# A change to a kernel

A Trainium2 kernel in Tile for eight cores. Each change is traced through the code before it is run; then its result is given, and at the end why.

## The inputs

From the reference program:

~~~python
kernel_name = 'mk_seq_postln_d1_jaxref_r4_ce2c85'
~~~

The reference program's inputs, by name, type and shape, before any split over the cores:

~~~text
L0_attn_x: bfloat16 [1, 4096, 256]
L0_attn_W_in: bfloat16 [1024, 256]
L0_attn_W_conv: bfloat16 [512, 1, 4]
L0_attn_b_conv: bfloat16 [512]
L0_attn_W_dt: bfloat16 [512, 512]
L0_attn_b_dt: bfloat16 [512]
L0_attn_W_B: bfloat16 [16, 512]
L0_attn_W_C: bfloat16 [16, 512]
L0_attn_A_log: bfloat16 [512, 16]
L0_attn_W_out: bfloat16 [256, 512]
L0_ffn_router_weight: bfloat16 [32, 256]
L0_ffn_e_score_bias: bfloat16 [32]
L0_ffn_gate_up_proj: bfloat16 [32, 256, 256]
L0_ffn_down_proj: bfloat16 [32, 256, 128]
L0_ffn_shared_gate_w: bfloat16 [256, 256]
L0_ffn_shared_up_w: bfloat16 [256, 256]
L0_ffn_shared_down_w: bfloat16 [256, 256]
~~~

## The kernel

This version passes the check below. Lines that stand in the diff are not repeated here, as marked.

~~~python
import numpy as np
from concourse import mybir
import concourse.bass as bass
F = mybir.dt.float32
B = mybir.dt.bfloat16
ALU = mybir.AluOpType
# ... lines 7 to 40 stand in the diff
        tc.sbuf_pool(name="w", bufs=1) as wp,
        tc.sbuf_pool(name="st", bufs=2) as st,
# ... lines 43 to 103 stand in the diff
            if ev[0] % 2:
                V.tensor_copy(dst, src)
            else:
# ... lines 107 to 136 stand in the diff
            for c2 in range(2):
                for o in range(4):
# ... lines 139 to 161 stand in the diff
            for b2 in range(2):
                ps = pm.tile([128, 2, 256], F, name="xi_ps", tag="mm")
# ... lines 164 to 173 stand in the diff
                for q, xi in enumerate((xi_hi, xi_lo)):
                    for k in range(4):
                        P.matmul(ca[:, b, :], dg[:, b, k, :], xi[:, b, k:k + 128], start=False, stop=(q == 1 and k == 3))
            th = fr.tile([128, 4, 128], F, name="th")
            S.activation(th[:], ca[:], AF.Tanh, scale=0.5)
            u2 = fr.tile([128, 4, 128], F, name="u2")
            V.scalar_tensor_tensor(u2[:], th[:], 1.0, ca[:], ALU.add, ALU.mult)
# ... lines 181 to 314 stand in the diff
            mv = bk.tile([128, 2], F, name="bmv")
            V.bn_aggr(mv[:], stt[:])
            ve = bk.tile([128, 1], F, name="ve")
            V.tensor_scalar(ve[:], mv[:, 1:2], 1e-5, None, ALU.add)
# ... lines 319 to 332 stand in the diff
                for b in range(4):
                    P.matmul(op[:], gg[:, b, :], woutT[:, b, :], start=(n == 0), stop=(n == 7))
                    n += 1
            r = bk.tile([128, 256], F, name="r")
# ... lines 337 to 342 stand in the diff
            xth = bk.tile([128, 2, 128], B, name="xth")
            xtl = bk.tile([128, 2, 128], B, name="xtl")
            S.copy(xth[:], xtp[:])
            V.tensor_tensor(xtl[:], xtp[:], xth[:], ALU.subtract)
            lg = pm.tile([128, 32], F, name="lg", tag="mm")
            n = 0
            for xx in (xth, xtl):
# ... lines 350 to 355 stand in the diff
            V.tensor_scalar(nmx[:], mx[:], -1.0, None, ALU.mult)
            pe_ = bk.tile([128, 32], F, name="pe_")
            sm = bk.tile([128, 1], F, name="sm")
            S.activation(pe_[:], lg[:], AF.Exp, bias=nmx[:], accum_out=sm[:])
            rc = bk.tile([128, 1], F, name="rc")
            V.reciprocal(rc[:], sm[:])
            pn = bk.tile([128, 32], F, name="pn")
            V.tensor_scalar(pn[:], pe_[:], rc[:], None, ALU.mult)
            co = bk.tile([128, 32], F, name="co")
            V.tensor_tensor(co[:], pn[:], ebias[:], ALU.add)
            t8 = bk.tile([128, 8], F, name="t8")
            V.max(t8[:], co[:])
            ws = bk.tile([128, 32], F, name="ws")
            wsum = bk.tile([128, 1], F, name="wsum")
            V.scalar_tensor_tensor(ws[:], co[:], t8[:, 5:6], pn[:], ALU.is_ge, ALU.mult, accum_out=wsum[:])
            V.tensor_scalar(wsum[:], wsum[:], 1e-12, None, ALU.max)
            rw = bk.tile([128, 1], F, name="rw")
            V.reciprocal(rw[:], wsum[:])
            wb = bk.tile([128, 32], B, name="wb")
            V.tensor_scalar(wb[:], ws[:], rw[:], 0.5, ALU.mult, ALU.mult)
            wtp = pm.tile([32, 128], B, name="wtp", tag="mm")
# ... lines 377 to 431 stand in the diff
~~~

## The check

Each version is built for the chip and then run in the instruction-level simulator with its race detector on. The run must end, and the outputs must be finite and agree with the reference within bounds. A version can fail by a data race, a semaphore race, a deadlock, NaN or inf, wrong values, a read of memory that it has not written, or a refusal by the build. The simulator fills memory that was never written with NaN and refuses most reads of bytes that still belong to an earlier tile. Tile gives a tile its slot at its first write; tiles of one tag take their slots in the order in which the code first writes them, while other ready work may be reordered; a deadlock over slots is found when the kernel is built. The race detector takes semaphore waits and drains, with what follows from them, as order. Queue order serves between TensorE's matmuls and transposes, except in the row-tile case below; on another engine it does not order a compute instruction's write after an earlier compute instruction's read, whatever the distance. It also counts as data races, when nothing orders them, two engines on one PSUM bank and 32-partition quadrant, reads included; two matmuls from different row tiles of one tiling mode into one bank and quadrant; and two Pool instructions in which different Q7 cores both read or both write the same 16 partitions, the cores being counted from each operand's start partition. A wait on an engine's compute instruction covers its earlier compute instructions. Most reads of SBUF or PSUM bytes last written under another tensor's name are refused, padding included.

## Change 1, to the kernel above

~~~diff
--- before.py
+++ after.py
@@ -7,34 +7,40 @@
 AF = mybir.ActivationFunctionType
 GROUPS = [list(range(8))]
 NJ = 4
+ALL = ("core_a", "core_b", "hbm")
 def input_shard_spec():
-    return {}
+    return {"L0_ffn_gate_up_proj": (ALL, None, None), "L0_ffn_down_proj": (ALL, None, None)}
 def _consts():
     k = np.arange(128)
     ident = np.eye(128, dtype=np.float32)
-    m = np.arange(128)
-    sel = np.zeros((128, 8, 128), np.float32)
-    for g in range(8):
-        sel[:, g, :] = (k[:, None] % 64) == (8 * g + m[None, :] // 16)
-    selbc = np.zeros((128, 2, 128), np.float32)
-    selbc[:64, 0, :] = (k[:64, None] % 32) == (m[None, :] % 16)
-    selbc[:64, 1, :] = (k[:64, None] % 32) == (16 + m[None, :] % 16)
     ysel = np.zeros((128, 8, 64), np.float32)
     for g in range(8):
         ysel[:, g, :] = (8 * g + k[:, None] // 16) == np.arange(64)[None, :]
-    cb = np.concatenate([sel.reshape(128, -1), selbc.reshape(128, -1)], 1)
-    mask = np.ones((8, 12), np.float32)
-    mask[0, 0:3] = 0.0
-    return ident, cb, ysel.reshape(128, -1), mask
+    mask = np.ones((8, NJ), np.float32)
+    mask[0, 0] = 0.0
+    return ident, ysel.reshape(128, -1), mask
+def _weave(main, sides):
+    live = [[g, at, rate, 0.0] for g, at, rate in sides]
+    for i, _ in enumerate(main):
+        for s in live:
+            if i >= s[1] and s[0] is not None:
+                s[3] += s[2]
+                while s[3] >= 1.0 and s[0] is not None:
+                    s[3] -= 1.0
+                    if next(s[0], "end") == "end":
+                        s[0] = None
+    for s in live:
+        if s[0] is not None:
+            for _ in s[0]:
+                pass
 def kernel(tc, ins, outs):
     nc = tc.nc
     V, G, S, P, Y = nc.vector, nc.gpsimd, nc.scalar, nc.tensor, nc.sync
     I = {k.replace("L0_", ""): v for k, v in ins.items()}
     x = I["attn_x"]
     out = outs[0]
-    ident_c, cb_c, ysel_c, mask_c = _consts()
+    ident_c, ysel_c, mask_c = _consts()
     ident_d = nc.inline_tensor(ident_c, name="c_ident")
-    cb_d = nc.inline_tensor(cb_c, name="c_cb")
     ysel_d = nc.inline_tensor(ysel_c, name="c_ysel")
     mask_d = nc.inline_tensor(mask_c, name="c_mask")
     with (
@@ -43,61 +49,46 @@
         tc.sbuf_pool(name="fr", bufs=1) as fr,
         tc.sbuf_pool(name="sc", bufs=3) as sc,
         tc.sbuf_pool(name="bk", bufs=1) as bk,
-        tc.psum_pool(name="pbc", bufs=2) as pbc,
         tc.psum_pool(name="py", bufs=1) as py,
-        tc.psum_pool(name="pm", bufs=2) as pm,
-        tc.psum_pool(name="pa", bufs=1) as pa,
+        tc.psum_pool(name="pm", bufs=4) as pm,
+        tc.psum_pool(name="pa", bufs=2) as pa,
     ):
+        identf = wp.tile([128, 128], F, name="identf")
+        S.dma_start(out=identf[:], in_=ident_d[:])
+        win_n = st.tile([128, 4, 256], B, name="win_n", tag="gn", bufs=2)
+        wi = I["attn_W_in"][:, :].rearrange("(c p) h -> p c h", p=128)
+        S.dma_start(out=win_n[:], in_=wi[:, 0:4])
         pid = Y.partition_id()
         xn = wp.tile([128, NJ, 256], B, name="xn")
         x4 = x[0].rearrange("(j r p) h -> r p j h", j=NJ, r=8)
-        xh = wp.tile([12, 256], B, name="xh")
         Y.dma_start(out=xn[:], in_=x4[bass.ds(pid, 1)].rearrange("a p j h -> (a p) j h"))
+        xh = wp.tile([NJ, 3, 256], B, name="xh")
         xf = x[0]
-        prev = ((pid + 7) % 8) * 128 + 125
-        Y.dma_start(out=xh[0:3, :], in_=xf[bass.ds(prev, 3), :])
-        for j in range(1, NJ):
-            Y.dma_start(out=xh[3 * j:3 * j + 3, :], in_=xf[bass.ds(pid * 128 + (1024 * j - 3), 3), :])
-        mk = wp.tile([12, 1], F, name="mk")
+        xm = xf.rearrange("(m i) h -> m i h", i=128)[:, 125:128, :]
+        Y.dma_start(out=xh[1:NJ], in_=xm[bass.ds(pid + 7, 3, 8)])
+        Y.dma_start(out=xh[0:1], in_=xf[bass.ds(((pid + 7) % 8) * 128 + 125, 3), :].unsqueeze(0))
+        mk = wp.tile([NJ, 1], F, name="mk")
         Y.dma_start(out=mk[:], in_=mask_d[bass.ds(pid, 1), :].rearrange("a p -> p a"))
-        ident = wp.tile([128, 128], B, name="ident")
-        G.dma_start(out=ident[:], in_=ident_d[:])
-        identf = wp.tile([128, 128], F, name="identf")
-        S.dma_start(out=identf[:], in_=ident_d[:])
-        win_n = st.tile([128, 8, 256], B, name="win_n", tag="gn", bufs=3)
-        S.dma_start(out=win_n[:], in_=I["attn_W_in"][:, :].rearrange("(c p) h -> p c h", p=128))
         wconv = wp.tile([128, 4, 4], B, name="wconv")
         S.dma_start(out=wconv[:], in_=I["attn_W_conv"][:, 0, :].rearrange("(b p) k -> p b k", p=128))
-        wdt_n = st.tile([128, 4, 512], B, name="wdt_n", tag="gn", bufs=3)
+        wdt_n = st.tile([128, 4, 512], B, name="wdt_n", tag="gn4", bufs=1)
         S.dma_start(out=wdt_n[:], in_=I["attn_W_dt"][:, :].rearrange("(c p) h -> p c h", p=128))
-        wbc_n = st.tile([64, 512], B, name="wbc_n", bufs=1)
-        for q in range(2):
-            Y.dma_start(out=wbc_n[32 * q:32 * q + 16, :], in_=I["attn_W_B"][:, :])
-            Y.dma_start(out=wbc_n[32 * q + 16:32 * q + 32, :], in_=I["attn_W_C"][:, :])
         brow = wp.tile([1, 2, 512], B, name="brow")
         Y.dma_start(out=brow[:, 0, :], in_=I["attn_b_conv"][:].unsqueeze(0))
         Y.dma_start(out=brow[:, 1, :], in_=I["attn_b_dt"][:].unsqueeze(0))
-        cb = wp.tile([128, 10, 128], B, name="cb")
-        G.dma_start(out=cb[:], in_=cb_d[:, :].rearrange("p (a m) -> p a m", m=128))
-        alog = wp.tile([128, 8], B, name="alog")
-        al = I["attn_A_log"][:, :].rearrange("(b s a d) n -> s d n b a", b=4, s=8, a=2)
-        for b_ in range(4):
-            for a_ in range(2):
-                Y.dma_start(out=alog[:, 2 * b_ + a_:2 * b_ + a_ + 1],
-                            in_=al[bass.ds(pid, 1), :, :, b_, a_].rearrange("s d n -> (s d n)").unsqueeze(1))
+        wbc_n = st.tile([32, 512], B, name="wbc_n", bufs=1)
+        Y.dma_start(out=wbc_n[0:16, :], in_=I["attn_W_B"][:, :])
+        Y.dma_start(out=wbc_n[16:32, :], in_=I["attn_W_C"][:, :])
+        alog = wp.tile([8, 128], B, name="alog")
+        al = I["attn_A_log"][:, :].flatten().rearrange("(b s a q) -> s b a q", b=4, s=8, a=2)
+        for a_ in range(2):
+            Y.dma_start(out=alog[4 * a_:4 * a_ + 4, :], in_=al[bass.ds(pid, 1), :, a_, :].rearrange("s b q -> (s b) q"))
+        winz_n = st.tile([128, 4, 256], B, name="winz_n", tag="gn", bufs=2)
+        Y.dma_start(out=winz_n[:], in_=wi[:, 4:8])
         ysel = wp.tile([128, 8, 64], F, name="ysel")
         S.dma_start(out=ysel[:], in_=ysel_d[:, :].rearrange("p (a m) -> p a m", m=64))
-        wout_n = st.tile([128, 2, 512], B, name="wout_n", tag="dn", bufs=3)
-        Y.dma_start(out=wout_n[:], in_=I["attn_W_out"][:, :].rearrange("(c p) h -> p c h", p=128))
-        rt_n = st.tile([32, 256], B, name="rt_n", bufs=1)
-        Y.dma_start(out=rt_n[:], in_=I["ffn_router_weight"][:, :])
-        ebias_b = wp.tile([128, 32], B, name="ebias_b")
-        Y.dma_start(out=ebias_b[:], in_=I["ffn_e_score_bias"][:].partition_broadcast(128))
-        sg_n = st.tile([128, 2, 2, 256], B, name="sg_n", tag="dn", bufs=3)
-        Y.dma_start(out=sg_n[:, 0], in_=I["ffn_shared_gate_w"][:, :].rearrange("(c p) h -> p c h", p=128))
-        Y.dma_start(out=sg_n[:, 1], in_=I["ffn_shared_up_w"][:, :].rearrange("(c p) h -> p c h", p=128))
-        sd_n = st.tile([128, 2, 256], B, name="sd_n", bufs=1)
-        Y.dma_start(out=sd_n[:], in_=I["ffn_shared_down_w"][:, :].rearrange("(c p) h -> p c h", p=128))
+        ident = wp.tile([128, 128], B, name="ident")
+        V.tensor_copy(ident[:], identf[:])
         ev = [0]
         def evac(dst, src):
             ev[0] += 1
@@ -107,30 +98,33 @@
                 S.copy(dst, src)
         def tbank():
             return pm.tile([128, 8, 128], B, name="tb", tag="mm")
-        winT = wp.tile([128, 2, 1024], B, name="winT")
-        for k in range(2):
-            t = tbank()
-            for c in range(8):
-                P.transpose(t[:, c, :], win_n[:, c, 128 * k:128 * k + 128], ident[:])
-            evac(winT[:, k, :].rearrange("p (c m) -> p c m", c=8), t[:])
+        winT = wp.tile([128, 2, 2, 512], B, name="winT")
+        def prep_win(half, src):
+            t = tbank()
+            for k in range(2):
+                for c in range(4):
+                    P.transpose(t[:, 4 * k + c, :], src[:, c, 128 * k:128 * k + 128], ident[:])
+            evac(winT[:, half].rearrange("p k (c m) -> p (k c) m", c=4), t[:])
         xT = wp.tile([128, 2, NJ, 131], B, name="xT")
         t = tbank()
         for j in range(NJ):
             for k in range(2):
                 P.transpose(t[:, 4 * k + j, :], xn[:, j, 128 * k:128 * k + 128], ident[:])
         evac(xT[:, :, :, 3:131], t[:].rearrange("p (k j) m -> p k j m", k=2))
-        xhm = wp.tile([12, 256], B, name="xhm")
+        prep_win(0, win_n)
+        xhm = wp.tile([NJ, 3, 256], B, name="xhm")
         V.tensor_scalar(xhm[:], xh[:], mk[:], None, ALU.mult)
         t = tbank()
         for k in range(2):
-            P.transpose(t[:, k, 0:12], xhm[:, 128 * k:128 * k + 128], ident[0:12, 0:12])
-        evac(xT[:, :, :, 0:3], t[:, 0:2, 0:12].rearrange("p k (j m) -> p k j m", j=NJ))
+            for i in range(3):
+                P.transpose(t[:, 3 * k + i, 0:NJ], xhm[:, i, 128 * k:128 * k + 128], ident[0:NJ, 0:NJ])
+        evac(xT[:, :, :, 0:3], t[:, 0:6, 0:NJ].rearrange("p (k i) j -> p k j i", k=2))
         wcf = wp.tile([128, 4, 4], F, name="wcf")
         V.tensor_copy(wcf[:], wconv[:])
         dg = wp.tile([128, 4, 4, 128], B, name="dg")
         for b in range(4):
             for k in range(4):
-                V.tensor_scalar(dg[:, b, k, :], ident[:], wcf[:, b, k:k + 1], None, ALU.mult)
+                (V if k < 2 else G).tensor_scalar(dg[:, b, k, :], ident[:], wcf[:, b, k:k + 1], None, ALU.mult)
         wdtT = wp.tile([128, 4, 512], B, name="wdtT")
         for cc in range(2):
             t = tbank()
@@ -139,23 +133,25 @@
                     ci = 2 * cc + c2
                     P.transpose(t[:, 4 * c2 + o, :], wdt_n[:, o, 128 * ci:128 * ci + 128], ident[:])
             evac(wdtT[:, 2 * cc:2 * cc + 2, :].rearrange("p c (o m) -> p (c o) m", o=4), t[:])
-        wbcT = wp.tile([128, 4, 64], B, name="wbcT")
+        wbcT = wp.tile([128, 4, 2, 8, 16], B, name="wbcT")
         t = tbank()
         for c in range(4):
-            P.transpose(t[:, c, 0:64], wbc_n[:, 128 * c:128 * c + 128], ident[0:64, 0:64])
-        evac(wbcT[:], t[:, 0:4, 0:64])
+            P.transpose(t[:, c, 0:32], wbc_n[:, 128 * c:128 * c + 128], ident[0:32, 0:32])
+        for i in range(2):
+            (V.tensor_copy if i else S.copy)(wbcT[:, :, i], t[:, 0:4, 16 * i:16 * i + 16].unsqueeze(2).to_broadcast([128, 4, 8, 16]))
         brow2 = wp.tile([1, 512], B, name="brow2")
         V.tensor_scalar(brow2[:], brow[:, 1, :], 2.0, None, ALU.mult)
         ones1 = wp.tile([1, 128], B, name="ones1")
         V.memset(ones1[:], 1.0)
-        aneg = wp.tile([128, 8], F, name="aneg")
-        S.activation(aneg[:], alog[:], AF.Exp)
-        V.tensor_scalar(aneg[:], aneg[:], -1.0, None, ALU.mult)
-        ebias = wp.tile([128, 32], F, name="ebias")
-        V.tensor_copy(ebias[:], ebias_b[:])
         mhalf = wp.tile([128, 1], F, name="mhalf")
         V.memset(mhalf[:], -0.5)
-        recvs, bcs, szs = [], [], []
+        aneg = wp.tile([128, 8], F, name="aneg")
+        t = tbank()
+        P.transpose(t[:, 0, 0:8], alog[:], ident[0:8, 0:8])
+        S.activation(aneg[:], t[:, 0, 0:8], AF.Exp)
+        V.tensor_scalar(aneg[:], aneg[:], -1.0, None, ALU.mult)
+        prep_win(1, winz_n)
+        recvs, bcs = [], []
         def front(j):
             xi_hi = fr.tile([128, 4, 131], B, name="xi_hi")
             xi_lo = fr.tile([128, 4, 131], B, name="xi_lo")
@@ -164,10 +160,11 @@
                 for b in range(2):
                     bb = 2 * b2 + b
                     for k in range(2):
-                        P.matmul(ps[:, b, 0:131], winT[:, k, 128 * bb:128 * bb + 128], xT[:, k, j, :],
+                        P.matmul(ps[:, b, 0:131], winT[:, 0, k, 128 * bb:128 * bb + 128], xT[:, k, j, :],
                                  start=(k == 0), stop=(k == 1))
                 S.copy(xi_hi[:, 2 * b2:2 * b2 + 2, :], ps[:, :, 0:131])
                 V.tensor_tensor(xi_lo[:, 2 * b2:2 * b2 + 2, :], ps[:, :, 0:131], xi_hi[:, 2 * b2:2 * b2 + 2, :], ALU.subtract)
+            yield
             ca = pm.tile([128, 4, 128], F, name="ca", tag="mm")
             for b in range(4):
                 P.matmul(ca[:, b, :], brow[:, 0, 128 * b:128 * b + 128], ones1[:], start=True, stop=False)
@@ -181,134 +178,138 @@
             uh = fr.tile([128, 4, 128], B, name="uh")
             ul = fr.tile([128, 4, 128], B, name="ul")
             V.tensor_copy(uh[:], u2[:])
-            G.tensor_tensor(ul[:], u2[:], uh[:], ALU.subtract)
+            V.tensor_tensor(ul[:], u2[:], uh[:], ALU.subtract)
+            yield
             dtp = pm.tile([128, 4, 128], F, name="dtp", tag="mm")
             for b in range(4):
                 P.matmul(dtp[:, b, :], brow2[:, 128 * b:128 * b + 128], ones1[:], start=True, stop=False)
                 for q, uu in enumerate((uh, ul)):
                     for c in range(4):
                         P.matmul(dtp[:, b, :], wdtT[:, c, 128 * b:128 * b + 128], uu[:, c, :], start=False, stop=(q == 1 and c == 3))
-            bcp = pm.tile([64, 128], F, name="bcp", tag="mm")
-            for q, uu in enumerate((uh, ul)):
-                for c in range(4):
-                    P.matmul(bcp[:], wbcT[:, c, :], uu[:, c, :], start=(q == 0 and c == 0), stop=(q == 1 and c == 3))
-            bch = fr.tile([64, 128], B, name="bch")
-            bcm = fr.tile([64, 128], B, name="bcm", bufs=2)
-            S.copy(bch[:], bcp[:])
-            V.tensor_copy(bcm[0:32, :], bch[0:32, :])
-            V.tensor_tensor(bcm[32:64, :], bcp[32:64, :], bch[32:64, :], ALU.subtract)
-            dt = fr.tile([128, 4, 128], F, name="dt")
-            S.activation(dt[:], dtp[:], AF.Softplus, scale=0.5)
-            w = fr.tile([128, 4, 128], F, name="w")
-            V.scalar_tensor_tensor(w[:], u2[:], 0.125, dt[:], ALU.mult, ALU.mult)
-            pay = fr.tile([128, 2, 4, 2, 128], B, name="pay", bufs=1)
-            S.copy(pay[:, 0, :, 0, :], dt[:])
-            V.tensor_copy(pay[:, 0, :, 1, :], w[:])
-            G.tensor_tensor(pay[:, 1, :, 0, :], dt[:], pay[:, 0, :, 0, :], ALU.subtract)
-            G.tensor_tensor(pay[:, 1, :, 1, :], w[:], pay[:, 0, :, 1, :], ALU.subtract)
-            recv = fr.tile([128, 8, 256], B, name="recv", bufs=2)
-            bce = fr.tile([64, 8, 128], B, name="bce", bufs=2)
+            bcp = pm.tile([128, 2, 128], F, name="bcp", tag="mm")
+            for i in range(2):
+                for q, uu in enumerate((uh, ul)):
+                    for c in range(4):
+                        P.matmul(bcp[:, i, :], wbcT[:, c, i].rearrange("p d n -> p (d n)"), uu[:, c, :], start=(q == 0 and c == 0), stop=(q == 1 and c == 3))
+            pay = fr.tile([128, 4, 2, 128], F, name="pay")
+            S.activation(pay[:, :, 0, :], dtp[:], AF.Softplus, scale=0.5)
+            V.scalar_tensor_tensor(pay[:, :, 1, :], u2[:], 0.125, pay[:, :, 0, :], ALU.mult, ALU.mult)
+            bcm = fr.tile([128, 2, 128], F, name="bcm")
+            S.copy(bcm[:], bcp[:])
+            recv = fr.tile([64, 8, 256], F, name="recv", bufs=2)
+            bce = fr.tile([128, 8, 256], F, name="bce", bufs=2)
             with tc.collective(replica_groups=GROUPS, shared_outs=[recv[:], bce[:]], sems=2) as cc:
                 s0, s1 = cc.sems
-                n1 = cc.remote_dma_broadcast_einops(bce[:], bcm[:], remote_sem=s1, repeat="R p f -> S p R f")
                 n0 = cc.remote_dma_broadcast_einops(
-                    recv[:], pay[:].rearrange("p q b k f -> p q b (k f)"), remote_sem=s0,
-                    rearrange="R (S p) q b f -> S (q b p) R f")
+                    recv[:], pay[:].rearrange("p b k f -> p b (k f)"), remote_sem=s0,
+                    rearrange="R (S p) b f -> S (b p) R f")
+                n1 = cc.remote_dma_broadcast_einops(bce[:], bcm[:].rearrange("p i f -> p (i f)"), remote_sem=s1, repeat="R p f -> S p R f")
+                cc.wait_inc(s0, n0, acquire=[recv[:]])
                 cc.wait_inc(s1, n1, acquire=[bce[:]])
-                cc.wait_inc(s0, n0, acquire=[recv[:]])
-            zp = pm.tile([128, 4, 128], F, name="zp", tag="mm")
-            for b in range(4):
-                for k in range(2):
-                    P.matmul(zp[:, b, :], winT[:, k, 512 + 128 * b:512 + 128 * b + 128], xT[:, k, j, 3:131], start=(k == 0), stop=(k == 1))
-            tz = fr.tile([128, 4, 128], F, name="tz", tag="th")
-            S.activation(tz[:], zp[:], AF.Tanh, scale=0.5)
-            sz = fr.tile([128, 4, 128], F, name="sz", bufs=3)
-            V.scalar_tensor_tensor(sz[:], tz[:], 1.0, zp[:], ALU.add, ALU.mult)
             recvs.append(recv)
             bcs.append(bce)
-            szs.append(sz)
-        hprev = [None] * 8
+            yield
+        hl = [wp.tile([128, 8], F, name=f"hl{i}") for i in range(2)]
         yrs = []
         def scan(j):
-            recv, bce = recvs[j], bcs[j]
+            bce = bcs[j][:].rearrange("p r (k f) -> p r k f", k=2)
             ysb = sc.tile([64, 8, 128], F, name="ysb", bufs=1)
-            for hf in range(2):
-                BC = []
-                for i in range(2):
-                    ps = pbc.tile([128, 512], F, name="bc_ps", tag="dt")
-                    P.matmul(ps[:], cb[0:64, 8 + i, :], bce[:, 4 * hf:4 * hf + 4, :], start=True, stop=True)
-                    s_ = sc.tile([128, 512], F, name=f"bc{i}", bufs=2)
-                    S.copy(s_[:], ps[:])
-                    BC.append(s_)
-                yp = py.tile([64, 512], F, name="yp")
-                for g in range(8):
-                    dps = pbc.tile([128, 512], F, name="dps", tag="dt")
-                    P.matmul(dps[:], cb[:, g, :], recv[:, 4 * hf:4 * hf + 4, 0:128], start=True, stop=True)
-                    wps = pbc.tile([128, 512], F, name="wps", tag="wt")
-                    P.matmul(wps[:], cb[:, g, :], recv[:, 4 * hf:4 * hf + 4, 128:256], start=True, stop=True)
+            yps = [py.tile([64, 512], F, name=f"yp{hf}") for hf in range(2)]
+            for g in range(8):
+                init = hl[(j + 1) % 2][:, g:g + 1] if j else 0.0
+                for hf in range(2):
+                    rr = slice(4 * hf, 4 * hf + 4)
+                    dw = sc.tile([128, 4, 2, 128], F, name="dw", bufs=4)
+                    Y.dma_start(out=dw[:].rearrange("p r k f -> p (r k f)"),
+                                in_=recvs[j][8 * g:8 * g + 8, rr, :].rearrange("p r f -> p (r f)").unsqueeze(1).to_broadcast([8, 16, 1024]))
                     dA = sc.tile([128, 512], F, name="dA")
-                    S.activation(dA[:], dps[:], AF.Exp, scale=aneg[:, g:g + 1])
+                    S.activation(dA[:].rearrange("p (r f) -> p r f", r=4), dw[:, :, 0, :], AF.Exp, scale=aneg[:, 4 * (g % 2) + g // 2:4 * (g % 2) + g // 2 + 1])
                     dBu = sc.tile([128, 512], F, name="dBu", bufs=2)
-                    V.tensor_tensor(dBu[:], wps[:], BC[0][:], ALU.mult)
-                    h = sc.tile([128, 512], F, name="h", bufs=9)
-                    init = 0.0 if hprev[g] is None else hprev[g][:, 511:512]
+                    V.tensor_tensor(dBu[:].rearrange("p (r f) -> p r f", r=4), dw[:, :, 1, :], bce[:, rr, 0, :], ALU.mult)
+                    h = sc.tile([128, 512], F, name="h", bufs=3)
                     V.tensor_tensor_scan(h[:], dA[:], dBu[:], init, ALU.mult, ALU.add)
-                    hprev[g] = h
+                    init = h[:, 511:512]
                     hC = sc.tile([128, 512], F, name="hC", bufs=2)
-                    G.tensor_tensor(hC[:], h[:], BC[1][:], ALU.mult)
-                    P.matmul(yp[:], ysel[:, g, :], hC[:], start=(g == 0), stop=(g == 7))
-                S.copy(ysb[:, 4 * hf:4 * hf + 4, :], yp[:].rearrange("p (r f) -> p r f", r=4))
+                    G.tensor_tensor(hC[:].rearrange("p (r f) -> p r f", r=4), h[:].rearrange("p (r f) -> p r f", r=4), bce[:, rr, 1, :], ALU.mult)
+                    P.matmul(yps[hf][:], ysel[:, g, :], hC[:], start=(g == 0), stop=(g == 7))
+                    if hf and j < NJ - 1:
+                        G.tensor_copy(hl[j % 2][:, g:g + 1], h[:, 511:512])
+                    if hf and g == 7:
+                        for q in range(2):
+                            S.copy(ysb[:, 4 * q:4 * q + 4, :], yps[q][:].rearrange("p (r f) -> p r f", r=4))
+                    yield
             yr = bk.tile([128, 4, 128], F, name="yr", bufs=2)
             with tc.collective(replica_groups=GROUPS, shared_outs=[yr[:]], sems=1) as cc:
                 (s0,) = cc.sems
                 n0 = cc.remote_dma_broadcast_einops(yr[:], ysb[:], remote_sem=s0, rearrange="R (b p) S f -> S (R p) b f", sizes={"p": 16})
                 cc.wait_inc(s0, n0, acquire=[yr[:]])
             yrs.append(yr)
-        guT = wp.tile([128, 34, 2, 2, 128], B, name="guT")
-        dnT = wp.tile([128, 34, 256], B, name="dnT")
+        wall = wp.tile([128, 32, 768], B, name="wall")
+        wsh = wp.tile([128, 2, 768], B, name="wsh")
         woutT = wp.tile([128, 4, 256], B, name="woutT")
         rT = wp.tile([128, 2, 32], B, name="rT")
+        ebias = wp.tile([128, 32], F, name="ebias")
         def prep_moe():
+            gn = st.tile([128, 4, 2, 256], B, name="gn", tag="gn4", bufs=1)
+            Y.dma_start(out=gn[:], in_=I["ffn_gate_up_proj"][:, :, :].rearrange("e (c p) h -> p e c h", p=128))
+            dn = st.tile([128, 4, 2, 128], B, name="dn", tag="gn", bufs=2)
+            Y.dma_start(out=dn[:], in_=I["ffn_down_proj"][:, :, :].rearrange("e (c p) i -> p e c i", p=128))
+            own = st.tile([128, 4, 768], B, name="own", bufs=1)
+            yield
+            for e2 in range(2):
+                t = tbank()
+                for e in range(2):
+                    for c in range(2):
+                        for k in range(2):
+                            P.transpose(t[:, 4 * e + 2 * c + k, :], gn[:, 2 * e2 + e, c, 128 * k:128 * k + 128], ident[:])
+                S.copy(own[:, 2 * e2:2 * e2 + 2, 0:512], t[:].rearrange("p (e q) m -> p e (q m)", e=2))
+                yield
+            t = tbank()
+            for e in range(4):
+                for c in range(2):
+                    P.transpose(t[:, 2 * e + c, :], dn[:, e, c, :], ident[:])
+            S.copy(own[:, :, 512:768], t[:].rearrange("p (e q) m -> p e (q m)", e=4))
+            with tc.collective(replica_groups=GROUPS, shared_outs=[wall[:]], sems=1) as cc:
+                (s0,) = cc.sems
+                n0 = cc.remote_dma_broadcast_einops(wall[:].rearrange("p (r e) m -> p r (e m)", r=8), own[:].rearrange("p e m -> p (e m)"),
+                                                    remote_sem=s0, repeat="R p f -> S p R f")
+                cc.wait_inc(s0, n0, acquire=[wall[:]])
+            yield
+            wout_n = st.tile([128, 2, 512], B, name="wout_n", tag="gn", bufs=2)
+            Y.dma_start(out=wout_n[:], in_=I["attn_W_out"][:, :].rearrange("(c p) h -> p c h", p=128))
+            rt_n = st.tile([32, 256], B, name="rt_n", bufs=1)
+            Y.dma_start(out=rt_n[:], in_=I["ffn_router_weight"][:, :])
+            ebias_b = st.tile([128, 32], B, name="ebias_b", bufs=1)
+            Y.dma_start(out=ebias_b[:], in_=I["ffn_e_score_bias"][:].partition_broadcast(128))
+            sg_n = st.tile([128, 2, 2, 256], B, name="sg_n", tag="gn4", bufs=1)
+            Y.dma_start(out=sg_n[:, 0], in_=I["ffn_shared_gate_w"][:, :].rearrange("(c p) h -> p c h", p=128))
+            Y.dma_start(out=sg_n[:, 1], in_=I["ffn_shared_up_w"][:, :].rearrange("(c p) h -> p c h", p=128))
+            sd_n = st.tile([128, 2, 256], B, name="sd_n", tag="wbc_n", bufs=1)
+            Y.dma_start(out=sd_n[:], in_=I["ffn_shared_down_w"][:, :].rearrange("(c p) h -> p c h", p=128))
+            yield
             t = tbank()
             for b in range(4):
                 for c in range(2):
                     P.transpose(t[:, 2 * b + c, :], wout_n[:, c, 128 * b:128 * b + 128], ident[:])
-            evac(woutT[:].rearrange("p b (c m) -> p (b c) m", c=2), t[:])
+            S.copy(woutT[:].rearrange("p b (c m) -> p (b c) m", c=2), t[:])
             t = tbank()
             for k in range(2):
                 P.transpose(t[:, k, 0:32], rt_n[:, 128 * k:128 * k + 128], ident[0:32, 0:32])
-            evac(rT[:], t[:, 0:2, 0:32])
-            gup = I["ffn_gate_up_proj"][:, :, :].rearrange("e (c p) h -> p e c h", p=128)
-            dnp = I["ffn_down_proj"][:, :, :].rearrange("e (c p) i -> p e c i", p=128)
-            for q in range(8):
-                gn = st.tile([128, 4, 2, 256], B, name="gn", tag="gn", bufs=3)
-                Y.dma_start(out=gn[:], in_=gup[:, 4 * q:4 * q + 4])
-                dn = st.tile([128, 4, 2, 128], B, name="dn", tag="dn", bufs=3)
-                S.dma_start(out=dn[:], in_=dnp[:, 4 * q:4 * q + 4])
-                for e2 in range(2):
-                    t = tbank()
-                    for e in range(2):
-                        for c in range(2):
-                            for k in range(2):
-                                P.transpose(t[:, 4 * e + 2 * c + k, :], gn[:, 2 * e2 + e, c, 128 * k:128 * k + 128], ident[:])
-                    e0 = 4 * q + 2 * e2
-                    evac(guT[:, e0:e0 + 2].rearrange("p e c k m -> p (e c k) m"), t[:])
-                t = tbank()
-                for e in range(4):
-                    for c in range(2):
-                        P.transpose(t[:, 2 * e + c, :], dn[:, e, c, :], ident[:])
-                evac(dnT[:, 4 * q:4 * q + 4, :].rearrange("p e (c m) -> p (e c) m", c=2), t[:])
+            S.copy(rT[:], t[:, 0:2, 0:32])
+            V.tensor_copy(ebias[:], ebias_b[:])
+            yield
             t = tbank()
             for i in range(2):
                 for c in range(2):
                     for k in range(2):
                         P.transpose(t[:, 4 * i + 2 * c + k, :], sg_n[:, c, i, 128 * k:128 * k + 128], ident[:])
-            evac(guT[:, 32:34].rearrange("p e c k m -> p (e c k) m"), t[:])
+            S.copy(wsh[:, :, 0:512], t[:].rearrange("p (e q) m -> p e (q m)", e=2))
             t = tbank()
             for i in range(2):
                 for c in range(2):
                     P.transpose(t[:, 2 * i + c, :], sd_n[:, c, 128 * i:128 * i + 128], ident[:])
-            evac(dnT[:, 32:34, :].rearrange("p e (c m) -> p (e c) m", c=2), t[:, 0:4, :])
+            S.copy(wsh[:, :, 512:768], t[:, 0:4, :].rearrange("p (e q) m -> p e (q m)", e=2))
+            yield
         def layernorm(r, o):
             stt = bk.tile([128, 6], F, name="bst")
             V.bn_stats(stt[:], r[:])
@@ -319,14 +320,26 @@
             rs = bk.tile([128, 1], F, name="rs")
             G.tensor_tensor(rs[:], ve[:], mhalf[:], ALU.pow)
             V.tensor_scalar(o[:], r[:], mv[:, 0:1], rs[:], ALU.subtract, ALU.mult)
+        wdram = [nc.dram_tensor(f"wdram{j}", [32, 128], B) for j in range(NJ)]
         def back(j):
-            yr, sz = yrs[j], szs[j]
-            g2 = bk.tile([128, 4, 128], F, name="g2")
+            last = j == NJ - 1
+            zp = pm.tile([128, 4, 128], F, name="zp", tag="mm")
+            for b in range(4):
+                for k in range(2):
+                    P.matmul(zp[:, b, :], winT[:, 1, k, 128 * b:128 * b + 128], xT[:, k, j, 3:131], start=(k == 0), stop=(k == 1))
+            tz = bk.tile([128, 4, 128], F, name="tz")
+            S.activation(tz[:], zp[:], AF.Tanh, scale=0.5)
+            sz = bk.tile([128, 4, 128], F, name="sz", bufs=1)
+            V.scalar_tensor_tensor(sz[:], tz[:], 1.0, zp[:], ALU.add, ALU.mult)
+            yield
+            yr = yrs[j]
+            g2 = bk.tile([128, 4, 128], F, name="g2", tag="tz")
             V.tensor_tensor(g2[:], yr[:], sz[:], ALU.mult)
             gh = bk.tile([128, 4, 128], B, name="gh")
             gl = bk.tile([128, 4, 128], B, name="gl")
             V.tensor_copy(gh[:], g2[:])
             V.tensor_tensor(gl[:], g2[:], gh[:], ALU.subtract)
+            yield
             op = pa.tile([128, 256], F, name="op", tag="acc")
             n = 0
             for gg in (gh, gl):
@@ -337,6 +350,7 @@
             V.scalar_tensor_tensor(r[:], op[:], 0.5, xn[:, j, :], ALU.mult, ALU.add)
             x1 = bk.tile([128, 256], F, name="x1", bufs=2)
             layernorm(r, x1)
+            yield
             xtp = pm.tile([128, 2, 128], F, name="xtp", tag="mm")
             for k in range(2):
                 P.transpose(xtp[:, k, :], x1[:, 128 * k:128 * k + 128], identf[:])
@@ -350,6 +364,7 @@
                 for k in range(2):
                     P.matmul(lg[:], xx[:, k, :], rT[:, k, :], start=(n == 0), stop=(n == 3))
                     n += 1
+            yield
             mx = bk.tile([128, 1], F, name="mx")
             V.reduce_max(mx[:], lg[:], axis=mybir.AxisListType.X)
             nmx = bk.tile([128, 1], F, name="nmx")
@@ -377,55 +392,51 @@
             P.transpose(wtp[:], wb[:], ident[:])
             wt = bk.tile([32, 128], B, name="wt")
             V.tensor_copy(wt[:], wtp[:])
+            wbc = st.tile([128, 32, 128], B, name="wbc", tag="own", bufs=1)
+            Y.dma_start(out=wdram[j][:], in_=wt[:])
+            Y.dma_start(out=wbc[:].rearrange("p e t -> p (e t)"), in_=wdram[j][:].flatten().partition_broadcast(128))
+            yield
             acc = pa.tile([128, 256], F, name="acc", tag="acc")
-            for q in range(9):
+            for q in (8, 0, 1, 2, 3, 4, 5, 6, 7):
                 ne = 4 if q < 8 else 2
-                if q < 8:
-                    wp_ = pm.tile([128, 4, 128], F, name="wp_", tag="mm")
-                    for e in range(4):
-                        P.matmul(wp_[:, e, :], ident[0:32, 4 * q + e:4 * q + e + 1].to_broadcast([32, 128]), wt[:], start=True, stop=True)
-                    wbc = bk.tile([128, 4, 128], B, name="wbc", bufs=2)
-                    S.copy(wbc[:], wp_[:])
+                W = wall[:, 4 * q:4 * q + 4] if q < 8 else wsh
                 gp = pm.tile([128, 4, 128], F, name="gp", tag="mm")
                 up = pm.tile([128, 4, 128], F, name="up", tag="mm")
                 for c, pt in enumerate((gp, up)):
                     for e in range(ne):
                         for k in range(2):
-                            P.matmul(pt[:, e, :], guT[:, 4 * q + e, c, k, :],
-                                     xth[:, k, :], start=(k == 0), stop=(k == 1))
+                            o_ = 256 * c + 128 * k
+                            P.matmul(pt[:, e, :], W[:, e, o_:o_ + 128], xth[:, k, :], start=(k == 0), stop=(k == 1))
                 tg = bk.tile([128, 4, 128], B, name="tg", bufs=2)
                 S.activation(tg[:, 0:ne], gp[:, 0:ne], AF.Tanh, scale=0.5)
                 t1 = bk.tile([128, 4, 128], B, name="t1", bufs=2)
                 V.scalar_tensor_tensor(t1[:, 0:ne], tg[:, 0:ne], 1.0, gp[:, 0:ne], ALU.add, ALU.mult)
                 t2 = bk.tile([128, 4, 128], B, name="t2", bufs=2)
                 if q < 8:
-                    V.tensor_tensor(t2[:], up[:], wbc[:], ALU.mult)
+                    V.tensor_tensor(t2[:], up[:], wbc[:, 4 * q:4 * q + 4], ALU.mult)
                 else:
                     V.tensor_scalar(t2[:, 0:ne], up[:, 0:ne], 0.5, None, ALU.mult)
                 hm = bk.tile([128, 4, 128], B, name="hm", bufs=2)
-                V.tensor_tensor(hm[:, 0:ne], t1[:, 0:ne], t2[:, 0:ne], ALU.mult)
+                (V if last else G).tensor_tensor(hm[:, 0:ne], t1[:, 0:ne], t2[:, 0:ne], ALU.mult)
                 for e in range(ne):
-                    P.matmul(acc[:], hm[:, e, :], dnT[:, 4 * q + e, :], start=(q == 0 and e == 0), stop=(q == 8 and e == 1))
-            r2 = bk.tile([128, 256], F, name="r2")
+                    P.matmul(acc[:], hm[:, e, :], W[:, e, 512:768], start=(q == 8 and e == 0), stop=(q == 7 and e == 3))
+                yield
+            r2 = bk.tile([128, 256], F, name="r2", tag="r")
             V.tensor_tensor(r2[:], acc[:], x1[:], ALU.add)
             o = bk.tile([128, 256], B, name="o")
             layernorm(r2, o)
-            og = bk.tile([128, 8, 256], B, name="og")
+            og = st.tile([128, 8, 256], B, name="og", tag="gn4", bufs=1)
             with tc.collective(replica_groups=GROUPS, shared_outs=[og[:]], sems=1) as cc:
                 (s0,) = cc.sems
                 n0 = cc.remote_dma_broadcast_einops(og[:], o[:], remote_sem=s0, repeat="R p f -> S p R f")
                 cc.wait_inc(s0, n0, acquire=[og[:]])
             Y.dma_start(out=out[0, 1024 * j:1024 * j + 1024, :].rearrange("(r p) h -> p r h", r=8), in_=og[:])
-        front(0)
-        front(1)
-        scan(0)
-        prep_moe()
-        front(2)
-        scan(1)
-        back(0)
-        front(3)
-        scan(2)
-        back(1)
-        scan(3)
-        back(2)
-        back(3)
+            yield
+        for _ in front(0):
+            pass
+        _weave(scan(0), [(front(1), 4, 0.4), (prep_moe(), 1, 0.7)])
+        _weave(scan(1), [(back(0), 2, 1.1), (front(2), 1, 0.5)])
+        _weave(scan(2), [(back(1), 2, 1.1), (front(3), 1, 0.5)])
+        _weave(scan(3), [(back(2), 2, 1.1)])
+        for _ in back(3):
+            pass
~~~

### Trace

1. The diff, hunk by hunk.
   - Header: the two expert weights are sharded over eight cores. `sel`/`selbc` go, the mask becomes [8,4], and `_weave` is new.
   - Pools: `pbc` goes, `pm` gets 4 buffers and `pa` gets 2.
   - Loads: `win_n` is split into two halves on tag "gn", `wdt_n` takes "gn4", `xh` is [4,3,256], `wbc_n` [32,512], `alog` [8,128].
   - Preparation: `winT` by halves, `xhm` per tap, `dg` partly on Pool, `wbcT` replicated over d, `aneg` through a transpose.
   - `front`: yields, an fp32 `pay`, `recv` [64,8,256], `bce` [128,8,256].
   - `scan`: loops swapped, `dw` broadcast by DMA, carries in `hl`, two `yp` tiles.
   - `prep_moe`: each core transposes 4 experts and broadcasts them into `wall`.
   - `back`: `zp`/`sz` move in, `wbc` goes through DRAM `wdram`, expert order is 8,0..7, `hm` may run on Pool, `og` takes "gn4".
   - Driver: `_weave` interleaves the generators.

2. PSUM. Tag mm takes 4 banks, acc takes 2, and `yp0` and `yp1` take one each: 8 of 8. Each tile is at most 2 KiB: `tb` is 8·128·2 and `bcp` is 1 KiB. It closes with no bank spare.

3. SBUF, bytes per partition, each tile padded to 32.
   - wp: 28,224 up to `hl`, then wall 49,152, wsh 3,072, woutT 2,048, rT 128, ebias 128; 82,752.
   - st: gn 4,096, gn4 4,096, wbc_n 1,024, own/wbc 8,192, rt_n 512, ebias_b 64; 17,984.
   - fr: xi 2,112, th 2,048, u2 2,048, uh/ul 2,048, pay 4,096, bcm 1,024, recv 16,384, bce 16,384; 46,144.
   - sc: ysb 4,096, dw 16,384, dA 6,144, dBu 4,096, h 6,144, hC 4,096; 40,960.
   - bk: yr 4,096, tz 2,048, sz 2,048, gh/gl 2,048, r 1,024, x1 2,048, xth/xtl 1,024, the four bf16 MoE tags 8,192, o 512, small ones 1,184; 24,224.
   The sum is 212,064. The Trainium skill's SBUF page gives about 208 KiB usable, 212,992 bytes. It fits by less than 1,000 bytes.

4. Halo rows. `xm[bass.ds(pid + 7, 3, 8)]` picks blocks pid+7, pid+15, pid+23 of 32. Chunk j needs block 8j+pid−1, which matches for j=1..3; the largest is 30. Row 0 takes block (pid+7)%8, and core 0 masks it by `mask[0, 0] = 0.0`. The transposes fill `t[:, 3 * k + i, 0:NJ]`, and the evacuation view `p (k i) j -> p k j i` puts tap i at column i. How the builder bounds a stepped dynamic slice is not printed.

5. Channel layout. `R (S p) b f -> S (b p) R f` gives receiver partition 16b+p. Group g takes partitions 8g..8g+7, so b=g//2 and a=g%2. Each row is repeated 16 times, so `dw` partition is 16d+n. `alog[4a+b]` holds q=16d+n, and the scale column is `4 * (g % 2) + g // 2`; g=0, 3, 7 give columns 0, 5, 7, which are right. `wbcT` columns are (d n), so `bce` carries B[n] or C[n] at the same partition. `ysel` sends group g to rows 8g+d, which is 16b+p again. The values line up.

6. `dw` DMA shapes. Destination is [128,1024]; source is `[8, 16, 1024]` with a zero step. Element counts agree at 131,072, and walking both gives the intended repeat. The Trainium skill's DMA page says a source may repeat, while a destination may not. The destination names each element once. Whether the builder wants equal ranks is not printed; the printed lines show no conflict of count or order.

7. Carry. At j=0 the first half takes 0.0 and the second takes `h[:, 511:512]`. At g=7 of j=0, `hl[0]` column 7 is written. At j=1, `hl[(j + 1) % 2]` is `hl[0]`, while writes go to `hl[1]`; j=2 reverses; j=3 reads `hl[0]` and writes none. Every column is written before its read. `h` has 3 slots with one earlier tile needed, which suffices.

8. Pool additions. `dg`, `hl`, `hC` and `hm` all have SBUF operands starting at partition 0 over 128 partitions, so each Q7 core keeps its own 16. None touches PSUM: `hm` reads `t1` and `t2` in SBUF. No cross-core overlap arises.

9. `_weave` ordering. `scan(0)` yields 16 times; `front(1)` has 3 yields and `prep_moe` 7, and what is left is drained by `for _ in s[0]`. So `recvs[1]` exists before `scan(1)`. The scan's last `next` runs the `yr` exchange before the drain, so `yrs[0]` exists before `back(0)`. `wall` is complete before `back(0)` reads it.

10. Could the mm slots deadlock? Only `lg` stays live across a yield. Between its matmuls and `reduce_max`, at most one `front` step runs, and a step writes at most two mm tiles (`ps` twice, or `dtp` and `bcp`). With `lg` that is three of four. `acc` and `op` use two slots and one `back` is live at a time. No cycle.

11. Shared SBUF tags, in first-write order.
    - gn: win_n, winz_n, dn, wout_n. dn waits for the win_n transposes, wout_n for those of winz_n, all earlier in the code.
    - gn4: wdt_n, gn, sg_n, og.
    - own: own, then wbc four times; the send of `own` precedes `back(0)`.
    - tz: tz is consumed by `sz` before g2. r: r is consumed by layernorm before r2.
    Each earlier tile's last reader comes first in code, so the waits resolve.

12. Expert weights. `own` column 256c+128k comes from bank slot 4e+2c+k, and `W[:, e, o_:o_ + 128]` reads `o_ = 256 * c + 128 * k`. Down is at 512..767. Core R fills `wall` rows 4R..4R+3, right if the shard order follows the core number; that mapping is not printed. `acc` starts at q=8, e=0 and stops at q=7, e=3, the real first and last.

13. `bcp` groups. i=0 finishes before i=1 starts in the same bank. The Trainium skill's PSUM page says a starting matmul clears bits and not data, so the finished half survives.

14. `wdram`. `Y.dma_start(out=wdram[j][:], in_=wt[:])` is followed by a read of it on the same queue. The DMA page says queue order does not order a dependent DMA, so a semaphore wait is needed. Does one exist? `wdram` is not a pool tile; Tile generates its waits from RAW/WAR/WAW accesses per instruction, and both accesses name the same tensor in whole. Nothing printed exempts it; one tensor per j leaves only this RAW. This is the thinnest place, since whether plain DRAM tensors enter that history is not printed.

15. PSUM operands. `aneg` reads bf16 in PSUM after an 8-column transpose, an even count. `wbcT` is read from one bank by ScalarE and VectorE in turn, a pair that Tile's bank tracking serializes.

16. Weighing. Layout, carries, slots and banks close by count, and the space fits narrowly. No certain fault was found. The riskiest new access is the read back of `wdram[j]`, closed by the dependence of the `wbc` load on the store naming the same tensor; next are the DMA's differing ranks and the shard order. The forecast is a pass.

Verdict before the run: it passes the check (chance of passing: 73 in 100).

### Result

The version passed the check.

## Why change 1 passed

A near version read memory that it had not written, or went out of bounds:

~~~text
concourse.bass_interp.WorkerFailure: Worker process crashed during simulation: 1 (exit code 1), 2 (exit code 1), 3 (exit code 1), 4 (exit code 1), 5 (exit code 1), 6 (exit code 1), 7 (exit code 1), 8 (exit code 1)
Worker 1 raised ValueError: xh_126: access pattern [[768, 3], [1, 768]] at element offset 768, with 2-byte elements, spans bytes [0, 1536) of each partition, counted from the tensor's first byte there, but the tensor's bytes there are [0, 512). On trn2 a run past the end does not wrap into the next partition: it lands on whatever is allocated after the tensor in the same one. Keep the access inside the tensor, or allocate one tensor that covers the whole range
[cut]
~~~

From that version to this one:

~~~diff
--- before.py
+++ after.py
@@ -17,6 +17,6 @@
     for g in range(8):
         ysel[:, g, :] = (8 * g + k[:, None] // 16) == np.arange(64)[None, :]
-    mask = np.ones((8, 12), np.float32)
-    mask[0, 0:3] = 0.0
+    mask = np.ones((8, NJ), np.float32)
+    mask[0, 0] = 0.0
     return ident, ysel.reshape(128, -1), mask
 def _weave(main, sides):
@@ -63,10 +63,10 @@
         x4 = x[0].rearrange("(j r p) h -> r p j h", j=NJ, r=8)
         Y.dma_start(out=xn[:], in_=x4[bass.ds(pid, 1)].rearrange("a p j h -> (a p) j h"))
-        xh = wp.tile([12, 256], B, name="xh")
+        xh = wp.tile([NJ, 3, 256], B, name="xh")
         xf = x[0]
         xm = xf.rearrange("(m i) h -> m i h", i=128)[:, 125:128, :]
-        Y.dma_start(out=xh[3:12, :].rearrange("(j i) h -> j i h", i=3), in_=xm[bass.ds(pid + 7, 3, 8)])
-        Y.dma_start(out=xh[0:3, :], in_=xf[bass.ds(((pid + 7) % 8) * 128 + 125, 3), :])
-        mk = wp.tile([12, 1], F, name="mk")
+        Y.dma_start(out=xh[1:NJ], in_=xm[bass.ds(pid + 7, 3, 8)])
+        Y.dma_start(out=xh[0:1], in_=xf[bass.ds(((pid + 7) % 8) * 128 + 125, 3), :].unsqueeze(0))
+        mk = wp.tile([NJ, 1], F, name="mk")
         Y.dma_start(out=mk[:], in_=mask_d[bass.ds(pid, 1), :].rearrange("a p -> p a"))
         wconv = wp.tile([128, 4, 4], B, name="wconv")
@@ -82,5 +82,6 @@
         alog = wp.tile([8, 128], B, name="alog")
         al = I["attn_A_log"][:, :].flatten().rearrange("(b s a q) -> s b a q", b=4, s=8, a=2)
-        Y.dma_start(out=alog[:].rearrange("(b a) q -> b a q", a=2), in_=al[bass.ds(pid, 1)].rearrange("s b a q -> (s b) a q"))
+        for a_ in range(2):
+            Y.dma_start(out=alog[4 * a_:4 * a_ + 4, :], in_=al[bass.ds(pid, 1), :, a_, :].rearrange("s b q -> (s b) q"))
         winz_n = st.tile([128, 4, 256], B, name="winz_n", tag="gn", bufs=2)
         Y.dma_start(out=winz_n[:], in_=wi[:, 4:8])
@@ -112,10 +113,11 @@
         evac(xT[:, :, :, 3:131], t[:].rearrange("p (k j) m -> p k j m", k=2))
         prep_win(0, win_n)
-        xhm = wp.tile([12, 256], B, name="xhm")
+        xhm = wp.tile([NJ, 3, 256], B, name="xhm")
         V.tensor_scalar(xhm[:], xh[:], mk[:], None, ALU.mult)
         t = tbank()
         for k in range(2):
-            P.transpose(t[:, k, 0:12], xhm[:, 128 * k:128 * k + 128], ident[0:12, 0:12])
-        evac(xT[:, :, :, 0:3], t[:, 0:2, 0:12].rearrange("p k (j m) -> p k j m", j=NJ))
+            for i in range(3):
+                P.transpose(t[:, 3 * k + i, 0:NJ], xhm[:, i, 128 * k:128 * k + 128], ident[0:NJ, 0:NJ])
+        evac(xT[:, :, :, 0:3], t[:, 0:6, 0:NJ].rearrange("p (k i) j -> p k j i", k=2))
         wcf = wp.tile([128, 4, 4], F, name="wcf")
         V.tensor_copy(wcf[:], wconv[:])
@@ -222,5 +224,5 @@
                                 in_=recvs[j][8 * g:8 * g + 8, rr, :].rearrange("p r f -> p (r f)").unsqueeze(1).to_broadcast([8, 16, 1024]))
                     dA = sc.tile([128, 512], F, name="dA")
-                    S.activation(dA[:].rearrange("p (r f) -> p r f", r=4), dw[:, :, 0, :], AF.Exp, scale=aneg[:, g:g + 1])
+                    S.activation(dA[:].rearrange("p (r f) -> p r f", r=4), dw[:, :, 0, :], AF.Exp, scale=aneg[:, 4 * (g % 2) + g // 2:4 * (g % 2) + g // 2 + 1])
                     dBu = sc.tile([128, 512], F, name="dBu", bufs=2)
                     V.tensor_tensor(dBu[:].rearrange("p (r f) -> p r f", r=4), dw[:, :, 1, :], bce[:, rr, 0, :], ALU.mult)
~~~

The place most easily broken is the halo load, where one DMA now fetches three chunks' rows. The near version kept `xh` as `[12, 256]` and wrote `xh[3:12, :].rearrange("(j i) h -> j i h", i=3)`, which splits the partition dimension. The message shows the resulting pattern on `xh_126`: `[[768, 3], [1, 768]]` at offset 768. Steps of 768 elements are three 256-element rows, and each run of 768 elements covers bytes [0, 1536) of a partition that holds only [0, 512).

The rule comes from the message and from the Trainium skill's DMA page: an SBUF access takes its partition from dim 0 alone, and a run past the tensor's row does not wrap into the next partition.

This version makes `xh` `[NJ, 3, 256]`. A partition now holds 1,536 bytes, so `xh[1:NJ]` is three partitions with one full row each, and `xh[0:1]` is one. The rest follows that layout: the mask is `[8, NJ]` with `mask[0, 0] = 0.0`, the transposes run per tap, and one evacuation copy puts the taps back in order through `p (k i) j -> p k j i`.

The near version's `alog[:].rearrange("(b a) q -> b a q", a=2)` split partitions too. It became two slices, `alog[4 * a_:4 * a_ + 4, :]`, with `aneg` columns reindexed to match. No printed message names that access.

On a chip. No chip run of this version is shown, and a pass in the simulator leaves that open.

The trace in hindsight. Step 4 decided the halo: it checked the source blocks, the mask and the tap order. It never set the bytes written per partition against the new `xh`, which is the point the near version failed on: 3·256·2 = 1,536, exactly the row. Step 5 checked the reindexed `aneg` columns correctly.

Step 10's "Only `lg` stays live across a yield" answers a question about mm slots, and of mm-tagged tiles it holds; `sz`, `x1`, `xth` and `acc` stay live too but take no mm slot. Step 11's list leaves out the tag `wbc_n`, shared by `wbc_n` and `sd_n`; there too the earlier tile's last readers, the transposes for `wbcT`, come first in code.

The pass settles doubts left on unseen ground: the builder's bounding of the stepped dynamic slice (step 4), the unequal ranks of the `dw` DMA (step 6), shard order (step 12) and tracking of `wdram` (step 14). It also confirms that the space fits; the sum's exact margin is not shown by the run.

To carry over. When a DMA into SBUF is merged or reshaped, check that only dim 0 of its access pattern moves across partitions and that each partition's run fits the tile's own row; then follow the new layout into the mask, transposes and column indices that read it.
